# A change to a kernel

A Trainium2 kernel in Tile for eight cores. Each change is traced through the code before it is run; then its result is given, and at the end why.

## The inputs

From the reference program:

~~~python
kernel_name = 'mk_conv_attn_hybrid_d2_conv_nhwc384_r4_77bb5d'
~~~

The reference program's inputs, by name, type and shape, before any split over the cores:

~~~text
x: bfloat16 [8, 32, 32, 96]
L0_conv_Wg: bfloat16 [96, 8]
L0_conv_bg: bfloat16 [8]
L0_conv_W1: bfloat16 [8, 96, 384]
L0_conv_b1: bfloat16 [8, 384]
L0_conv_W2: bfloat16 [8, 384, 96]
L0_conv_b2: bfloat16 [8, 96]
L1_attn_w_attn: bfloat16 [288, 96]
L1_attn_b_attn: bfloat16 [288]
L1_attn_w_proj: bfloat16 [96, 96]
L1_attn_b_proj: bfloat16 [96]
L1_ffn_gate_w: bfloat16 [96, 4]
L1_ffn_gate_b: bfloat16 [4]
L1_ffn_w1: bfloat16 [4, 96, 384]
L1_ffn_b1: bfloat16 [4, 384]
L1_ffn_w2: bfloat16 [4, 384, 96]
L1_ffn_b2: bfloat16 [4, 96]
~~~

## The kernel

This version passes the check below.

~~~python
from concourse import bass, mybir
from concourse.masks import make_identity
from concourse.libnrt import PhysicalAddress, get_dma_mask_from_physical, logical_to_physical_core_id
BF = mybir.dt.bfloat16
F32 = mybir.dt.float32
ACTF = mybir.ActivationFunctionType
ALU = mybir.AluOpType
AX = mybir.AxisListType.X
ENG = mybir.EngineType
def input_shard_spec():
    return {"x": (("core_a", "core_b", "hbm"), None, None, None)}
def kernel(tc, ins, outs):
    nc = tc.nc
    out = outs[0]
    P = 128
    D = 96
    HID = 384
    C = 8
    NE0 = 8
    NE1 = 4
    H = 6
    ins = {k: v[tuple(slice(None) for _ in v.shape)] for k, v in ins.items()}
    out = out[tuple(slice(None) for _ in out.shape)]
    with (
        tc.tile_pool(name="w", bufs=1) as wp,
        tc.tile_pool(name="work", bufs=2) as work,
        tc.tile_pool(name="hbuf", bufs=6) as hp,
        tc.tile_pool(name="pbig", bufs=2, space=bass.MemoryType.PSUM) as pbig,
        tc.tile_pool(name="py", bufs=3, space=bass.MemoryType.PSUM) as py,
        tc.tile_pool(name="psm", bufs=1, space=bass.MemoryType.PSUM) as psm,
        tc.manual_schedule(engines={ENG.Activation, ENG.DVE}),
    ):
        def sm(shape, dt=F32, name="sm"):
            return psm.tile(shape, dt, tag="sm", name=name)
        def yb(shape, dt=F32, name="yb"):
            return py.tile(shape, dt, tag="yb", name=name)
        def mm(o, lhsT, rhs, start=True, stop=True, **kw):
            return nc.tensor.matmul(o, lhsT, rhs, start=start, stop=stop, **kw)
        def blockmask(nblk, per, name):
            t = wp.tile([nblk * per, nblk, D], BF, name=name)
            nc.gpsimd.memset(t[:].rearrange("p a b -> p (a b)").bitcast(F32), 1.0019378662109375)
            nc.gpsimd.affine_select(
                out=t[:], in_=t[:], compare_op=ALU.is_ge, fill=0.0, base=0,
                pattern=[[-per, nblk], [0, D]], channel_multiplier=1,
            )
            nc.gpsimd.affine_select(
                out=t[:], in_=t[:], compare_op=ALU.is_ge, fill=0.0, base=per - 1,
                pattern=[[per, nblk], [0, D]], channel_multiplier=-1,
            )
            return t
        def ones_rows(t, eng):
            eng.memset(t[D : t.shape[0], :].bitcast(F32), 1.0019378662109375)
        x_tok = wp.tile([P, C, D], BF, name="x_tok")
        xf = ins["x"].rearrange("b h w d -> (b h w) d")
        nc.sync.dma_start(out=x_tok[:, 0:4, :], in_=xf[0:512].rearrange("(p c) d -> p c d", c=4))
        nc.scalar.dma_start(
            out=x_tok[:, 4:8, :].rearrange("p (a c) d -> p a c d", a=2),
            in_=xf[512:1024].rearrange("(a p c) d -> p a c d", a=2, c=2),
        )
        w1 = wp.tile([P, NE0, HID], BF, name="w1")
        w1v = ins["L0_conv_W1"].rearrange("e d f -> d e f")
        ones = wp.tile([P, 1], BF, name="ones")
        nc.vector.memset(ones[:], 1.0)
        tbl = wp.tile([P, 1], BF, name="tbl")
        mhalf = wp.tile([P, 8], F32, name="mhalf")
        nc.vector.memset(mhalf[:], -0.5)
        g3 = wp.tile([D, 32, 3], F32, name="g3")
        nc.vector.memset(g3[:], 1.0 / 3072.0)
        nc.vector.memset(w1[D:P].rearrange("p e f -> p (e f)").bitcast(F32), 0.0)
        nc.scalar.dma_start(out=w1[D : D + 1, :, :], in_=ins["L0_conv_b1"].unsqueeze(0))
        wg0 = wp.tile([D + 1, NE0], BF, name="wg0")
        nc.scalar.dma_start(out=wg0[0:D, :], in_=ins["L0_conv_Wg"][:, :])
        nc.sync.dma_start(out=w1[0:D, 0:2, :], in_=w1v[:, 0:2, :])
        nc.scalar.dma_start(out=wg0[D : D + 1, :], in_=ins["L0_conv_bg"].unsqueeze(0))
        nc.scalar.activation(tbl[:], ones[:], ACTF.Gelu)
        w2 = wp.tile([P, NE0, 3, D], BF, name="w2")
        w2v = ins["L0_conv_W2"].rearrange("e (p g) o -> p e g o", g=3)
        nc.scalar.dma_start(out=w2[:, 0:4], in_=w2v[:, 0:4])
        nc.sync.dma_start(out=w1[0:D, 2:8, :], in_=w1v[:, 2:8, :])
        nc.sync.dma_start(out=w2[:, 4:8], in_=w2v[:, 4:8])
        wat = wp.tile([D, 4, D], BF, name="wat")
        nc.sync.dma_start(out=wat[:, 0:3, :], in_=ins["L1_attn_w_attn"].rearrange("(s r) d -> r s d", s=3))
        nc.sync.dma_start(out=wat[:, 3, :], in_=ins["L1_attn_w_proj"][:, :])
        b2r = wp.tile([C * NE0, D], BF, name="b2r")
        nc.sync.dma_start(
            out=b2r[:], in_=ins["L0_conv_b2"].unsqueeze(0).to_broadcast([C, NE0, D])
        )
        waT = wp.tile([D + 1, 4, D], BF, name="waT")
        nc.sync.dma_start(out=waT[D : D + 1, 0:3, :], in_=ins["L1_attn_b_attn"].rearrange("(o s r) -> o s r", o=1, s=3))
        nc.sync.dma_start(out=waT[D : D + 1, 3, :], in_=ins["L1_attn_b_proj"].unsqueeze(0))
        wg1 = wp.tile([D + 1, NE1], BF, name="wg1")
        nc.sync.dma_start(out=wg1[0:D, :], in_=ins["L1_ffn_gate_w"][:, :])
        nc.sync.dma_start(out=wg1[D : D + 1, :], in_=ins["L1_ffn_gate_b"].unsqueeze(0))
        xnT = wp.tile([P, C * P], BF, name="xnT")
        ones_rows(xnT, nc.vector)
        x2T = wp.tile([P, C * P], BF, name="x2T")
        f1 = wp.tile([P, NE1, HID], BF, name="f1")
        nc.vector.memset(f1[D:P].rearrange("p e f -> p (e f)").bitcast(F32), 0.0)
        nc.sync.dma_start(out=f1[0:D, :, :], in_=ins["L1_ffn_w1"].rearrange("e d f -> d e f"))
        nc.sync.dma_start(out=f1[D : D + 1, :, :], in_=ins["L1_ffn_b1"].unsqueeze(0))
        f2 = wp.tile([P, NE1, 3, D], BF, name="f2")
        nc.sync.dma_start(out=f2[:], in_=ins["L1_ffn_w2"].rearrange("e (p g) o -> p e g o", g=3))
        fb2r = wp.tile([4 * NE1, D], BF, name="fb2r")
        nc.sync.dma_start(
            out=fb2r[:], in_=ins["L1_ffn_b2"].unsqueeze(0).to_broadcast([4, NE1, D])
        )
        ones_rows(x2T, nc.vector)
        ident = wp.tile([P, P], BF, name="ident")
        make_identity(nc, ident[:])
        nc.gpsimd.affine_select(
            out=g3[:], in_=g3[:], compare_op=ALU.is_ge, fill=0.0, base=0,
            pattern=[[-3, 32], [0, 3]], channel_multiplier=1,
        )
        nc.gpsimd.affine_select(
            out=g3[:], in_=g3[:], compare_op=ALU.is_ge, fill=0.0, base=2,
            pattern=[[3, 32], [0, 3]], channel_multiplier=-1,
        )
        b2blk = blockmask(C, NE0, "b2blk")
        fb2blk = blockmask(4, NE1, "fb2blk")
        warm = yb([P, 512], F32, "warm")
        for _ in range(5):
            mm(warm[:], ones[:].to_broadcast([P, P]), ones[:].to_broadcast([P, 512]))
        gram = sm([D, D + 1], F32, "gram")
        for i in range(8):
            xc = x_tok[:, i, :]
            mm(gram[:, 0:D], xc, xc, start=(i == 0), stop=(i == 7), skip_group_check=True)
            mm(gram[:, D : D + 1], xc, ones[:], start=False, stop=(i == 7), skip_group_check=True)
        xT_ps = yb([D, C * P], BF, "xT_ps")
        for i in range(8):
            nc.tensor.transpose(xT_ps[:, i * P : (i + 1) * P], x_tok[:, i, :], ident[:])
        junk = work.tile([D, D], F32, name="junk")
        st = work.tile([D, 3], F32, name="st")
        nc.vector.scalar_tensor_tensor(
            out=junk[:], in0=gram[:, 0:D], scalar=1.0, in1=ident[0:D, 0:D],
            op0=ALU.mult, op1=ALU.mult, accum_out=st[:, 1:2],
        )
        nc.vector.tensor_copy(out=st[:, 0:1], in_=gram[:, D : D + 1])
        nc.vector.tensor_scalar(out=st[:, 2:3], in0=gram[:, D : D + 1], scalar1=-1.0, scalar2=None, op0=ALU.mult)
        gst_ps = sm([D, 3], F32, "gst_ps")
        mm(gst_ps[:], g3[:].rearrange("p a b -> p (a b)"), st[:])
        for _ in range(4):
            mm(warm[:], ones[:].to_broadcast([P, P]), ones[:].to_broadcast([P, 512]))
        gst = work.tile([D, 3], F32, name="gst")
        nc.vector.tensor_copy(out=gst[:], in_=gst_ps[:])
        gvar = work.tile([D, 2], F32, name="gvar")
        nc.vector.scalar_tensor_tensor(
            out=gvar[:, 0:1], in0=gst[:, 0:1], scalar=gst[:, 2:3], in1=gst[:, 1:2],
            op0=ALU.mult, op1=ALU.add,
        )
        nc.vector.tensor_scalar(
            out=gvar[:, 0:1], in0=gvar[:, 0:1], scalar1=0.0, scalar2=1e-5, op0=ALU.max, op1=ALU.add
        )
        nc.gpsimd.tensor_tensor(out=gvar[:, 1:2], in0=gvar[:, 0:1], in1=mhalf[:D, 0:1], op=ALU.pow)
        for hf in range(2):
            hs = slice(hf * 512, hf * 512 + 512)
            nc.vector.tensor_scalar(
                out=xnT[0:D, hs], in0=xT_ps[:, hs], scalar1=gst[:, 2:3], scalar2=gvar[:, 1:2],
                op0=ALU.add, op1=ALU.mult,
            )
        xlT = wp.tile([D + 1, C * P], BF, name="xlT")
        yT = wp.tile([D + 1, C * P], BF, name="yT")
        va = wp.tile([P, C, H, 17], BF, name="va")
        wqk = wp.tile([D + 1, 2, P], BF, name="wqk")
        cmask = wp.tile([P, P], BF, name="cmask")
        kz = wp.tile([P, H, C * P], BF, name="kz")
        ones_rows(xlT, nc.gpsimd)
        nc.gpsimd.memset(va[:, :, :, 16:17], 1.0)
        nc.gpsimd.memset(wqk[:], 0.0)
        nc.gpsimd.memset(wqk[D : D + 1, 1, 0 : 17 * H].rearrange("p (h d) -> p h d", d=17)[:, :, 0:1], 1.0)
        nc.gpsimd.memset(cmask[:], 1.0)
        nc.gpsimd.affine_select(
            out=cmask[:], in_=cmask[:], compare_op=ALU.is_ge, fill=0.0, base=0,
            pattern=[[1, P]], channel_multiplier=-1,
        )
        nc.gpsimd.memset(kz[:, 0:3].rearrange("p h t -> p (h t)").bitcast(F32), 0.0)
        nc.gpsimd.memset(kz[:, 3:6].rearrange("p h t -> p (h t)").bitcast(F32), 0.0)
        ones_rows(yT, nc.gpsimd)
        acc = wp.tile([P, C, D], F32, name="acc")
        o_sb = wp.tile([P, C, D], BF, name="o_sb")
        gates = {"f": wp.tile([P, C, NE1], F32, name="gf")}
        def top2(lg, nch, E, name):
            m1 = work.tile([P, nch], F32, name=name + "m1")
            nc.vector.tensor_reduce(out=m1[:], in_=lg[:], axis=AX, op=ALU.max)
            l2 = work.tile([P, nch, E], F32, name=name + "l2")
            nc.vector.tensor_tensor(
                out=l2[:], in0=lg[:], in1=m1[:].unsqueeze(2).to_broadcast([P, nch, E]), op=ALU.is_ge
            )
            nc.vector.scalar_tensor_tensor(
                out=l2[:], in0=l2[:], scalar=-3.0e38, in1=lg[:], op0=ALU.mult, op1=ALU.add
            )
            m2 = work.tile([P, nch], F32, name=name + "m2")
            nc.vector.tensor_reduce(out=m2[:], in_=l2[:], axis=AX, op=ALU.max)
            mask = work.tile([P, nch, E], F32, name=name + "mask")
            nc.vector.tensor_tensor(
                out=mask[:], in0=lg[:], in1=m2[:].unsqueeze(2).to_broadcast([P, nch, E]), op=ALU.is_ge
            )
            return m1, m2, mask
        def top2_steps(lg, nch, E, name):
            m1 = work.tile([P, nch], F32, name=name + "m1")
            nc.vector.tensor_reduce(out=m1[:], in_=lg[:], axis=AX, op=ALU.max)
            yield 1
            l2 = work.tile([P, nch, E], F32, name=name + "l2")
            nc.vector.tensor_tensor(
                out=l2[:], in0=lg[:], in1=m1[:].unsqueeze(2).to_broadcast([P, nch, E]), op=ALU.is_ge
            )
            nc.vector.scalar_tensor_tensor(
                out=l2[:], in0=l2[:], scalar=-3.0e38, in1=lg[:], op0=ALU.mult, op1=ALU.add
            )
            m2 = work.tile([P, nch], F32, name=name + "m2")
            nc.vector.tensor_reduce(out=m2[:], in_=l2[:], axis=AX, op=ALU.max)
            yield 1
            mask = work.tile([P, nch, E], F32, name=name + "mask")
            nc.vector.tensor_tensor(
                out=mask[:], in0=lg[:], in1=m2[:].unsqueeze(2).to_broadcast([P, nch, E]), op=ALU.is_ge
            )
            return m1, m2, mask
        def conv_gates():
            lp = sm([P, C, NE0], F32, "lp")
            for c in range(C):
                mm(lp[:, c, :], xnT[0 : D + 1, c * P : (c + 1) * P], wg0[:])
            lg = work.tile([P, C, NE0], F32, name="clg")
            nc.vector.tensor_copy(out=lg[:], in_=lp[:])
            m1, m2, mask = top2(lg, C, NE0, "c")
            s = work.tile([P, C], F32, name="cs")
            nc.vector.tensor_tensor(out=s[:], in0=m1[:], in1=m2[:], op=ALU.add)
            d = work.tile([P, C, NE0], F32, name="cd")
            nc.vector.scalar_tensor_tensor(
                out=d[:], in0=s[:].unsqueeze(2).to_broadcast([P, C, NE0]), scalar=-0.5, in1=lg[:],
                op0=ALU.mult, op1=ALU.add,
            )
            t = work.tile([P, C, NE0], F32, name="ct")
            nc.scalar.activation(t[:], d[:], ACTF.Tanh)
            nc.vector.tensor_scalar(out=t[:], in0=t[:], scalar1=0.5, scalar2=0.5, op0=ALU.mult, op1=ALU.add)
            g = work.tile([P, C, NE0], F32, name="cg")
            nc.vector.tensor_tensor(out=g[:], in0=t[:], in1=mask[:], op=ALU.mult)
            gates["c"] = g
        def conv_bias():
            g = gates["c"]
            gb = work.tile([P, C * NE0], BF, name="cgb")
            nc.vector.tensor_copy(out=gb[:], in_=g[:].rearrange("p c e -> p (c e)"))
            nc.vector.tensor_tensor(
                out=b2blk[:], in0=b2blk[:], in1=b2r[:].unsqueeze(1).to_broadcast([C * NE0, C, D]), op=ALU.mult
            )
            nc.vector.tensor_tensor(
                out=fb2blk[:], in0=fb2blk[:], in1=fb2r[:].unsqueeze(1).to_broadcast([4 * NE1, 4, D]), op=ALU.mult
            )
            yield 3
            gp = sm([C * NE0, P], BF, "gp")
            nc.tensor.transpose(gp[:], gb[:], ident[:])
            gT = work.tile([C * NE0, P], BF, name="cgT")
            nc.vector.tensor_copy(out=gT[:], in_=gp[:])
            yield 2
            for hf in range(2):
                ap = sm([P, 4, D], F32, "ap")
                mm(ap[:], gT[:], b2blk[:, hf * 4 : hf * 4 + 4, :])
                bc = wp.tile([P, 4, D], F32, name="bc%d" % hf)
                if hf == 0:
                    nc.vector.tensor_copy(out=bc[:], in_=ap[:])
                    nc.gpsimd.tensor_tensor(out=acc[:, 0:4], in0=acc[:, 0:4], in1=bc[:], op=ALU.add)
                else:
                    nc.vector.tensor_tensor(out=bc[:], in0=ap[:], in1=x_tok[:, 4:8], op=ALU.add)
                    gates["bc"] = bc
                yield 1
        def wprep():
            wtp = sm([D, 4, D], BF, "wtp")
            for s in range(4):
                nc.tensor.transpose(wtp[:, s, :], wat[:, s, :], ident[:D, :D])
            nc.vector.tensor_copy(out=waT[0:D], in_=wtp[:])
            wv = waT[:, 0:2, :].rearrange("p s (h d) -> p s h d", d=16)
            wo = wqk[:, :, 0 : 17 * H].rearrange("p s (h d) -> p s h d", d=17)
            nc.vector.tensor_scalar(
                out=wo[:, 0, :, 1:17], in0=wv[:, 0], scalar1=0.25, scalar2=None, op0=ALU.mult
            )
            nc.vector.tensor_copy(out=wo[:, 1, :, 1:17], in_=wv[:, 1])
            yield 1
        def layernorm(s0, n, dst, name, gaps):
            stt = work.tile([P, n, 6], F32, name=name + "st")
            mvv = work.tile([P, n, 2], F32, name=name + "mv")
            for c in range(n):
                nc.vector.bn_stats(out=stt[:, c, :], in_=acc[:, s0 + c, :])
                if c == 1 and n > 2:
                    yield 1
            for c in range(n):
                nc.vector.bn_aggr(out=mvv[:, c, :], in_=stt[:, c, :])
            ve = work.tile([P, n], F32, name=name + "ve")
            nc.vector.tensor_scalar(out=ve[:], in0=mvv[:, :, 1], scalar1=1e-5, scalar2=None, op0=ALU.add)
            rs = work.tile([P, n], F32, name=name + "rs")
            nc.gpsimd.tensor_tensor(out=rs[:], in0=ve[:], in1=mhalf[:, 0:n], op=ALU.pow)
            yield gaps[0]
            xn = work.tile([P, n, D], BF, name=name + "xn")
            for c in range(n):
                nc.vector.tensor_scalar(
                    out=xn[:, c, :], in0=acc[:, s0 + c, :], scalar1=mvv[:, c, 0:1], scalar2=rs[:, c : c + 1],
                    op0=ALU.subtract, op1=ALU.mult,
                )
                if c == 1 and n > 2:
                    yield 1
            yield gaps[1]
            tp = sm([D, n, P], BF, name + "tp")
            for c in range(n):
                nc.tensor.transpose(tp[:, c, :], xn[:, c, :], ident[:])
            nc.vector.tensor_copy(out=dst, in_=tp[:])
            yield gaps[2]
        qf = wp.tile([P, C * P], BF, name="qf")
        kf = wp.tile([17 * H, C * P], BF, name="kf")
        def qkv(c0, n, gaps):
            hs = slice(c0 * P, (c0 + n) * P)
            yield from layernorm(c0, n, xlT[0:D, hs].rearrange("d (p c) -> d c p", c=n), "l1", gaps)
            qp = sm([P, n * P], F32, "qp")
            mm(qp[:], wqk[:, 0, :], xlT[:, hs])
            nc.vector.tensor_copy(out=qf[:, hs], in_=qp[:])
            yield 1
            kp = sm([P, n * P], F32, "kp")
            mm(kp[:], wqk[:, 1, :], xlT[:, hs])
            nc.vector.tensor_copy(out=kf[:, hs], in_=kp[0 : 17 * H, :])
            for h in range(H):
                rs = slice(17 * h, 17 * h + 17)
                nc.sync.dma_start(out=kz[rs, h, hs], in_=kf[rs, hs])
            yield 1
            vp = sm([P, n, D], F32, "vp")
            for c in range(n):
                cc = c0 + c
                mm(vp[:, c, :], xlT[:, cc * P : (cc + 1) * P], waT[:, 2, :])
            nc.vector.tensor_copy(
                out=va[:, c0 : c0 + n, :, 0:16],
                in_=vp[:].rearrange("p c (h d) -> p c h d", h=H),
            )
            yield 1
        def moe_units(s0, n, E, xT, w1t, w2t, gkey, last):
            ts = slice(s0 * P, (s0 + n) * P)
            w = n * P
            per = 1024 // w
            cur = {}
            def make(t):
                items = [divmod(per * t + i, 3) for i in range(per)]
                def produce():
                    hps = pbig.tile([P, 1024], F32, tag="big", name="hps")
                    for i, (e, f) in enumerate(items):
                        wv = w1t[:, e, :].rearrange("p (q g) -> p g q", g=3)
                        mm(hps[:, i * w : i * w + w], wv[:, f, :], xT[:, ts])
                    h = hp.tile([P, 1024], BF, tag="h", name="h")
                    nc.scalar.activation(h[:], hps[:], ACTF.Gelu)
                    cur[t] = h
                def consume():
                    h = cur.pop(t)
                    g = gates[gkey]
                    for i, (e, f) in enumerate(items):
                        if f == 0:
                            cur["y"] = yb([P, n, D], F32, "y")
                        y = cur["y"]
                        for c in range(n):
                            mm(y[:, c, :], h[:, i * w + c * P : i * w + (c + 1) * P], w2t[:, e, f, :],
                               start=(f == 0 and c == 0), stop=(f == 2), skip_group_check=True)
                        if f < 2:
                            continue
                        an = acc[:, s0 : s0 + n]
                        if e < E - 1 and not (last and s0):
                            tmp = work.tile([P, n, D], F32, tag="tmp", bufs=4, name="tmp")
                            nc.vector.tensor_tensor(
                                out=tmp[:], in0=y[:],
                                in1=g[:, s0 : s0 + n, e : e + 1].to_broadcast([P, n, D]), op=ALU.mult,
                            )
                            src = an
                            if not last and e == 0:
                                src = x_tok[:, 0:4] if s0 == 0 else gates["bc"][:, s0 - 4 : s0 - 4 + n]
                            nc.gpsimd.tensor_tensor(out=an, in0=tmp[:], in1=src, op=ALU.add)
                            continue
                        dst = o_sb if last and e == E - 1 else acc
                        for c in range(n):
                            nc.vector.scalar_tensor_tensor(
                                out=dst[:, s0 + c, :], in0=y[:, c, :], scalar=g[:, s0 + c, e : e + 1],
                                in1=acc[:, s0 + c, :], op0=ALU.mult, op1=ALU.add,
                            )
                return produce, consume
            return [make(t) for t in range(E * 3 // per)]
        o_tiles = {}
        def att_units(c0, n, order):
            cur = {"first": True}
            units = []
            banks = []
            for js in order:
                for h in range(H):
                    for j in js:
                        q0 = max(c0, j)
                        w = (c0 + n - q0) * P
                        if not banks or banks[-1][0] + w > 512:
                            banks.append([0, []])
                        banks[-1][1].append((j, h, q0, w, banks[-1][0]))
                        banks[-1][0] += w
            def make(bb):
                total = sum(b[0] for b in bb)
                items = [(j, h, q0, w, o + 512 * i) for i, b in enumerate(bb) for (j, h, q0, w, o) in b[1]]
                assert all(b[0] == 512 for b in bb[:-1])
                key = (bb[0][1][0][0], bb[0][1][0][1], c0)
                def produce():
                    s_ps = pbig.tile([P, 1024], F32, tag="big", name="s_ps")
                    for j, h, q0, w, o in items:
                        mm(s_ps[:, o : o + w], kz[:, h, j * P : (j + 1) * P], qf[:, q0 * P : q0 * P + w])
                    p = hp.tile([P, 1024], BF, tag="h", name="p")
                    nc.scalar.activation(p[:, 0:total], s_ps[:, 0:total], ACTF.Exp)
                    cur[key] = p
                def consume():
                    p = cur.pop(key)
                    diag = [o for j, h, q0, w, o in items if j >= c0]
                    while diag:
                        k = 1
                        if len(diag) > 1:
                            d = diag[1] - diag[0]
                            while k < len(diag) and diag[k] - diag[k - 1] == d:
                                k += 1
                        if k > 1:
                            if d >= P and diag[0] + d * k <= 1024:
                                pv = p[:, diag[0] : diag[0] + d * k].rearrange("p (k d) -> p k d", d=d)[:, :, 0:P]
                            else:
                                k = 1
                        if k == 1:
                            pv = p[:, diag[0] : diag[0] + P].unsqueeze(1)
                        nc.vector.tensor_tensor(
                            out=pv, in0=pv, in1=cmask[:].unsqueeze(1).to_broadcast([P, k, P]), op=ALU.mult
                        )
                        diag = diag[k:]
                    if cur["first"]:
                        o_tiles[c0] = yb([P, n, H, 17], F32, "o_ps")
                    o_ps = o_tiles[c0]
                    for j, h, q0, w, o in items:
                        for c in reversed(range(q0, c0 + n)):
                            mm(o_ps[:, c - c0, h, :], p[:, o + (c - q0) * P : o + (c - q0 + 1) * P], va[:, j, h, :],
                               start=cur["first"], stop=(j == c), skip_group_check=True)
                            cur["first"] = False
                return produce, consume
            for i in range(0, len(banks), 2):
                units.append(make(banks[i : i + 2]))
            return units
        def att_finish(c0, n, gaps):
            ts = slice(c0 * P, (c0 + n) * P)
            sl = slice(c0, c0 + n)
            o_ps = o_tiles[c0]
            rden = work.tile([P, n, H], F32, name="rden")
            nc.vector.reciprocal(out=rden[:], in_=o_ps[:, :, :, 16])
            y = work.tile([P, n, D], BF, name="yn")
            nc.vector.tensor_tensor(
                out=y[:].rearrange("p c (h d) -> p c h d", h=H), in0=o_ps[:, :, :, 0:16],
                in1=rden[:].unsqueeze(3).to_broadcast([P, n, H, 16]), op=ALU.mult,
            )
            yield gaps[0]
            tp = sm([D, n * P], BF, "ytp")
            for c in range(n):
                nc.tensor.transpose(tp[:, c * P : (c + 1) * P], y[:, c, :], ident[:])
            nc.vector.tensor_copy(out=yT[0:D, ts], in_=tp[:])
            yield gaps[1]
            pp = sm([P, n, D], F32, "pp")
            yv = yT[:, ts].rearrange("d (p c) -> d c p", c=n)
            for c in range(n):
                mm(pp[:, c, :], yv[:, c, :], waT[:, 3, :])
            nc.vector.tensor_tensor(out=acc[:, sl], in0=acc[:, sl], in1=pp[:], op=ALU.add)
            yield from layernorm(
                c0, n, x2T[0:D, ts].rearrange("d (c p) -> d c p", c=n), "l2", gaps[2]
            )
        def ffn_gates(c0, n, gaps):
            sl = slice(c0, c0 + n)
            lp = sm([P, n, NE1], F32, "flg")
            for c in range(n):
                mm(lp[:, c, :], x2T[0 : D + 1, (c0 + c) * P : (c0 + c + 1) * P], wg1[:])
            lg = work.tile([P, n, NE1], F32, name="flgs")
            nc.vector.tensor_copy(out=lg[:], in_=lp[:])
            gen = top2_steps(lg, n, NE1, "f")
            m1, m2, mask = yield from gen
            d = work.tile([P, n, NE1], F32, name="fd")
            nc.vector.tensor_tensor(
                out=d[:], in0=lg[:], in1=m1[:].unsqueeze(2).to_broadcast([P, n, NE1]), op=ALU.subtract
            )
            yield gaps[0]
            t = work.tile([P, n, NE1], F32, name="ft")
            nc.scalar.activation(t[:], d[:], ACTF.Tanh, scale=0.5)
            yield gaps[1]
            den = work.tile([P, n, NE1], F32, name="fden")
            nc.vector.tensor_scalar(out=den[:], in0=t[:], scalar1=-1.0, scalar2=1.0, op0=ALU.mult, op1=ALU.add)
            nc.vector.reciprocal(out=den[:], in_=den[:])
            ex = work.tile([P, n, NE1], F32, name="fex")
            nc.vector.scalar_tensor_tensor(
                out=ex[:], in0=t[:], scalar=1.0, in1=den[:], op0=ALU.add, op1=ALU.mult
            )
            z = work.tile([P, n], F32, name="fz")
            nc.vector.tensor_reduce(out=z[:], in_=ex[:], axis=AX, op=ALU.add)
            yield gaps[2]
            g = work.tile([P, n, NE1], F32, name="fg")
            nc.vector.tensor_tensor(out=g[:], in0=ex[:], in1=mask[:], op=ALU.mult)
            sg = work.tile([P, n], F32, name="fs")
            nc.vector.tensor_reduce(out=sg[:], in_=g[:], axis=AX, op=ALU.add)
            nc.vector.scalar_tensor_tensor(
                out=sg[:], in0=z[:], scalar=1e-9, in1=sg[:], op0=ALU.mult, op1=ALU.add
            )
            nc.vector.reciprocal(out=sg[:], in_=sg[:])
            nc.vector.tensor_tensor(
                out=gates["f"][:, sl], in0=g[:], in1=sg[:].unsqueeze(2).to_broadcast([P, n, NE1]), op=ALU.mult
            )
            gb = work.tile([P, n * NE1], BF, name="fgb")
            nc.vector.tensor_copy(out=gb[:], in_=gates["f"][:, sl].rearrange("p c e -> p (c e)"))
            yield gaps[3]
            gp = sm([n * NE1, P], BF, "fgp")
            nc.tensor.transpose(gp[:], gb[:], ident[:])
            gt = work.tile([n * NE1, P], BF, name="fgT")
            nc.vector.tensor_copy(out=gt[:], in_=gp[:])
            yield 1
            ap = sm([P, n, D], F32, "fap")
            mm(ap[:], gt[:], fb2blk[0 : n * NE1, 0:n, :])
            nc.vector.tensor_tensor(out=acc[:, sl], in0=acc[:, sl], in1=ap[:], op=ALU.add)
            yield 1
        units = []
        starts = []
        for u in (
            moe_units(0, 4, NE0, xnT, w1, w2, "c", False),
            moe_units(4, 2, NE0, xnT, w1, w2, "c", False),
            moe_units(6, 2, NE0, xnT, w1, w2, "c", False),
            att_units(0, 4, [[0], [1, 3], [2]]),
            att_units(4, 2, [[0], [1], [2], [3], [4], [5]]),
            att_units(6, 2, [[0], [1], [2], [3], [4], [5], [6], [7]]),
            moe_units(0, 4, NE1, x2T, f1, f2, "f", True),
            moe_units(4, 2, NE1, x2T, f1, f2, "f", True),
            moe_units(6, 2, NE1, x2T, f1, f2, "f", True),
        ):
            starts.append(len(units))
            units += u
        n = len(units)
        starts.append(n)
        bg = [
            (3, conv_bias(), 11, None),
            (2, wprep(), 10, None),
            (starts[1], qkv(0, 4, [2, 2, 1]), starts[3], None),
            (starts[2], qkv(4, 2, [2, 1, 1]), starts[4], None),
            (starts[3], qkv(6, 2, [2, 1, 1]), starts[5], None),
            (starts[4], att_finish(0, 4, [1, 1, [2, 2, 1]]), starts[6], None),
            (starts[4], ffn_gates(0, 4, [1, 1, 1, 1]), starts[6], 5),
            (starts[5], att_finish(4, 2, [1, 1, [2, 1, 1]]), starts[7], None),
            (starts[5], ffn_gates(4, 2, [1, 1, 1, 1]), starts[7], 7),
            (starts[6] - 1, att_finish(6, 2, [1, 1, [2, 1, 1]]), starts[8], None),
            (starts[6], ffn_gates(6, 2, [1, 1, 1, 1]), starts[8] + 3, 9),
        ]
        skips = [0] * len(bg)
        done = set()
        LOOK = 3
        for u in range(LOOK):
            units[u][0]()
        conv_gates()
        for t in range(n):
            for i, b in enumerate(bg):
                if b[2] == t + LOOK:
                    for _ in b[1]:
                        pass
                    done.add(i)
            if t + LOOK < n:
                units[t + LOOK][0]()
            units[t][1]()
            budget = 2 if starts[3] <= t < starts[6] else 1
            for i, b in enumerate(bg):
                if b[0] <= t and i not in done and (b[3] is None or b[3] in done):
                    if skips[i] > 0:
                        skips[i] -= 1
                    elif budget:
                        budget -= 1
                        r = next(b[1], None)
                        if r is None:
                            done.add(i)
                        else:
                            skips[i] = r - 1
        every = wp.tile([P, 7, C, D], BF, name="every")
        ov = out.rearrange("r h w d -> r (h w) d")
        groups = [(0, 4), (4, 2), (6, 2)]
        with tc.collective(replica_groups=[list(range(8))], shared_outs=[every[:]], sems=3) as cc:
            for arm in tc.SwitchCoreId([ENG.Pool, ENG.SP], n=128):
                rank = arm.logical % 8
                base = arm.logical - rank
                phys0 = logical_to_physical_core_id(base, 0)
                if rank:
                    pa = PhysicalAddress.from_phys(phys0)
                    mask = get_dma_mask_from_physical(int(arm) % 128, phys0)
                    for k, (c0, n) in enumerate(groups):
                        cc.remote_dma(
                            every[:, rank - 1, c0 : c0 + n, :], o_sb[:, c0 : c0 + n, :], remote_sem=cc.sems[k],
                            pid=pa.pnc, routing_id=pa.rid, dma_engine_mask=mask,
                        )
                else:
                    cc.wait_entry_barrier(synchronizes=[every[:]])
                    total = sum(
                        bin(get_dma_mask_from_physical(logical_to_physical_core_id(base + r, 0), phys0)).count("1")
                        for r in range(1, 8)
                    )
                    for k, (c0, n) in enumerate(groups):
                        ts = slice(c0 * P, (c0 + n) * P)
                        nc.sync.dma_start(
                            out=ov[0, ts].rearrange("(p c) d -> p c d", c=n), in_=o_sb[:, c0 : c0 + n, :]
                        )
                        cc.wait_inc(cc.sems[k], total, acquire=[every[:, :, c0 : c0 + n, :]])
                        nc.sync.dma_start(
                            out=ov[1:8, ts].rearrange("r (p c) d -> p r c d", c=n), in_=every[:, :, c0 : c0 + n, :]
                        )
~~~

## The check

Each version is built for the chip and then run in the instruction-level simulator with its race detector on. The run must end, and the outputs must be finite and agree with the reference within bounds. A version can fail by a data race, a semaphore race, a deadlock, NaN or inf, wrong values, a read of memory that it has not written, or a refusal by the build. The simulator fills memory that was never written with NaN and refuses most reads of bytes that still belong to an earlier tile. Tile gives a tile its slot at its first write; tiles of one tag take their slots in the order in which the code first writes them, while other ready work may be reordered; a deadlock over slots is found when the kernel is built. The race detector takes semaphore waits and drains, with what follows from them, as order. Queue order serves between TensorE's matmuls and transposes, except in the row-tile case below; on another engine it does not order a compute instruction's write after an earlier compute instruction's read, whatever the distance. It also counts as data races, when nothing orders them, two engines on one PSUM bank and 32-partition quadrant, reads included; two matmuls from different row tiles of one tiling mode into one bank and quadrant; and two Pool instructions in which different Q7 cores both read or both write the same 16 partitions, the cores being counted from each operand's start partition. A wait on an engine's compute instruction covers its earlier compute instructions. Most reads of SBUF or PSUM bytes last written under another tensor's name are refused, padding included.

## Change 1, to the kernel above

~~~diff
--- before.py
+++ after.py
@@ -355,6 +355,14 @@
                             continue
                         an = acc[:, s0 : s0 + n]
                         if e < E - 1 and not (last and s0):
+                            if not last and e == E - 2:
+                                part = work.tile([P, n, D], F32, tag="part", bufs=2, name="part")
+                                nc.vector.tensor_tensor(
+                                    out=part[:], in0=y[:],
+                                    in1=g[:, s0 : s0 + n, e : e + 1].to_broadcast([P, n, D]), op=ALU.mult,
+                                )
+                                cur["part"] = part
+                                continue
                             tmp = work.tile([P, n, D], F32, tag="tmp", bufs=4, name="tmp")
                             nc.vector.tensor_tensor(
                                 out=tmp[:], in0=y[:],
@@ -364,6 +372,15 @@
                             if not last and e == 0:
                                 src = x_tok[:, 0:4] if s0 == 0 else gates["bc"][:, s0 - 4 : s0 - 4 + n]
                             nc.gpsimd.tensor_tensor(out=an, in0=tmp[:], in1=src, op=ALU.add)
+                            continue
+                        if not last:
+                            part = cur["part"]
+                            for c in range(n):
+                                nc.vector.scalar_tensor_tensor(
+                                    out=part[:, c, :], in0=y[:, c, :], scalar=g[:, s0 + c, e : e + 1],
+                                    in1=part[:, c, :], op0=ALU.mult, op1=ALU.add,
+                                )
+                            nc.vector.tensor_tensor(out=an, in0=an, in1=part[:], op=ALU.add)
                             continue
                         dst = o_sb if last and e == E - 1 else acc
                         for c in range(n):
@@ -523,22 +540,22 @@
             units += u
         n = len(units)
         starts.append(n)
+        LOOK = 2
         bg = [
             (3, conv_bias(), 11, None),
             (2, wprep(), 10, None),
-            (starts[1], qkv(0, 4, [2, 2, 1]), starts[3], None),
-            (starts[2], qkv(4, 2, [2, 1, 1]), starts[4], None),
-            (starts[3], qkv(6, 2, [2, 1, 1]), starts[5], None),
+            (starts[1], qkv(0, 4, [2, 1, 1]), starts[3], None),
+            (starts[2] + 2, qkv(4, 2, [2, 1, 1]), starts[4], None),
+            (starts[3] + 2, qkv(6, 2, [2, 1, 1]), starts[5], None),
             (starts[4], att_finish(0, 4, [1, 1, [2, 2, 1]]), starts[6], None),
             (starts[4], ffn_gates(0, 4, [1, 1, 1, 1]), starts[6], 5),
             (starts[5], att_finish(4, 2, [1, 1, [2, 1, 1]]), starts[7], None),
             (starts[5], ffn_gates(4, 2, [1, 1, 1, 1]), starts[7], 7),
             (starts[6] - 1, att_finish(6, 2, [1, 1, [2, 1, 1]]), starts[8], None),
-            (starts[6], ffn_gates(6, 2, [1, 1, 1, 1]), starts[8] + 3, 9),
+            (starts[6], ffn_gates(6, 2, [1, 1, 1, 1]), starts[8] + LOOK, 9),
         ]
         skips = [0] * len(bg)
         done = set()
-        LOOK = 3
         for u in range(LOOK):
             units[u][0]()
         conv_gates()
@@ -551,13 +568,11 @@
             if t + LOOK < n:
                 units[t + LOOK][0]()
             units[t][1]()
-            budget = 2 if starts[3] <= t < starts[6] else 1
             for i, b in enumerate(bg):
                 if b[0] <= t and i not in done and (b[3] is None or b[3] in done):
                     if skips[i] > 0:
                         skips[i] -= 1
-                    elif budget:
-                        budget -= 1
+                    else:
                         r = next(b[1], None)
                         if r is None:
                             done.add(i)
~~~

### Trace

**Step 1. Hunks in order.**
- Hunk 1, in `consume`: a new branch for `not last and e == E - 2`. It writes a `part` tile (pool `work`, tag `part`, 2 bufs, [128, n, 96] F32) from `y` (PSUM, tag `yb`) and `g`.
- Hunk 2, in `consume`: for `not last` at the last expert, `scalar_tensor_tensor` updates `part` in place, then a DVE add of `part` into `acc`.
- Hunk 3: `LOOK = 2` moves above `bg` (it was 3). The starts of two `qkv` entries move by 2, one gap goes from 2 to 1, and the last deadline becomes `starts[8] + LOOK`.
- Hunk 4: `budget` goes, so every eligible background generator advances in each trip. Tags touched through this: `sm`, `yb` and the `work` names.

**Step 2. Which (e, last, s0) takes which branch.** With `last` false, E is 8. For e = 0..5 the old `tmp` path with the Pool add runs. For e = 6 `part` is written and `continue` follows. For e = 7 the first condition is false, `if not last:` is taken and it ends in `continue`. With `last` true, `not last and e == E - 2` is false, so e = 0..2 at s0 = 0 take `tmp`, and e = 3, or every e at s0 > 0, falls to `dst`. The FFN path is untouched.

**Step 3. Is `cur["part"]` written before it is read, and by the same group?** `cur` is one dictionary per `moe_units` call. For n = 4, per = 2: unit 10 has items 20 and 21, (6,2) and (7,0), so `part` is written there. Unit 11 has (7,1) and (7,2) and reads it. For n = 2, per = 4: unit 5 of the group has (6,2), (7,0), (7,1), (7,2), so write and read fall in one `consume`, in that order. The e = 6 write covers all of [P, n, D]. The in-place loop covers c = 0..n-1. Keys are integers, "y" and "part", so none clash. No unwritten byte is read.

**Step 4. Are the operands legal?** `part` = `y` (one PSUM input) × `g` (SBUF broadcast). `scalar_tensor_tensor` has `y` in PSUM, `part` in SBUF and a [P,1] F32 scalar. The final add has two SBUF inputs, both starting at partition 0. The Trainium skill's VectorE page warns about two SBUF inputs in different quadrants, and its PSUM page allows at most one PSUM tensor input. Both hold. Input and output of the in-place operations are the same elements, not a shifted overlap.

**Step 5. Does the sum stay right?** `acc` gets e = 0..5 from Pool, plus the bias add from `conv_bias` for chunks 0..3. The DVE add `an = an + part` contributes experts 6 and 7. Each term appears once. The DVE add reads what Pool last wrote, and the dependency on those tile bytes draws a semaphore. Only the rounding order differs.

**Step 6. Slots of `part`.** Three groups make three tiles. Each is last read by its own DVE add, which stands before the next group's e = 6 on DVE, so two slots suffice. Growth is 2 × 1536 B. The large SBUF items (`kz` 12288, `every` 10752, six `h` of 2048, `w1` 6144) leave the total near half of the usable space.

**Step 7. Unit numbers.** Conv: 12, 6, 6. Attention (0,4): 15 banks, 8 units. (4,2): 17 banks, 9 units. (6,2): 23 banks, 12 units. FFN: 6, 3, 3. So `starts` = 0, 12, 18, 24, 32, 41, 53, 59, 62, 65.

**Step 8. Is every background result written in time with LOOK 2?**
- `conv_bias`: t = 3, 6, 8, then flushed at t = 9 (`b[2] == t + LOOK`, 11). `acc[:, 0:4]` was first written at `consume` 1, and the bias add comes at t = 8. `gates["bc"]` exists at t = 9, and its first reader is unit 12.
- `wprep`: t = 2, before `qkv`.
- `qkv(0,4)`: t = 12, 13, 15, 16, 17, 18, 19, 20, ended at 21. Its first reader, unit 24, is produced at t = 22.
- `qkv(4,2)`: starts at 20, after `consume` 17 finished chunks 4 and 5, and ends at 27. Unit 32 is produced at t = 30.
- `qkv(6,2)`: 26 to 33. Unit 41 is produced at t = 39.

The later starts cost nothing in order.

**Step 9. The attention and FFN generators without `budget`.**
- Entry 5 runs t = 32..40 and ends at 41. Entry 6 then starts in the same trip, since `done` is updated first, and ends at 49. Unit 53 is produced at t = 51.
- Entry 7 runs 41..47 and entry 8 runs 47..55. Unit 59 is produced at t = 57.
- Entry 9 starts at 52, after `consume(52)` in the same trip, and ends at 58. `x2T` for unit 62 is written at 57 and read at t = 60.
- Entry 10 starts at 58, reaches its tanh segment at 61, and is flushed at t = 62 (deadline 64) before `units[62]` is consumed.

So `gates["f"]` and the `fap` add precede their readers.

**Step 10. Can several generators in one trip jam the single `sm` slot?** Each `sm` tile (`gp`, `ap`, `wtp`, `tp`, `qp`, `kp`, `vp`, `pp`, `lp`) is allocated, written and copied out between two yields. No `sm` tile lives across a yield, so interleaving keeps write, read, release in code order. No cycle arises.

**Step 11. Work tags across yields, with DVE held in written order.** Tags `l1…` are held by at most two `qkv` generators (overlap at t = 20 and 26). Tags `l2…` belong to entries 5, 7 and 9, at 34..40, 43..46 and 54..57, so they do not overlap. Tags `f…` overlap for entries 6 and 8 only at 47 and 48. Two buffers cover every case.

**Step 12. `yb` with three slots, and `h`.** `o_ps` for c0 = 0 lives from `consume` 24 to t = 32, c0 = 4 from 32 to 41, c0 = 6 from 41 to 52. At most two are live, and FFN `y` tiles begin at 53. At e = 6, `y` is released by the DVE multiply before the e = 7 `y` needs more. With LOOK 2, three `h` tiles are live against six buffers, fewer than before.

**Step 13. Names and last uses.** `LOOK` is defined before `bg` uses it. `budget` has no reader left. The collective code still reads `o_sb` after its last writes.

**Step 14. Weighing.** No fault was found. The riskiest new access is the DVE add of `part` into `acc`, which follows Pool adds to the same bytes. It is closed by the tracked dependency of `in0=an` on the Pool output `out=an`, and `qkv` reads `acc` only at `starts[1]` or later. What remains is unseen scheduler behaviour over slots. The forecast is a pass.

Verdict before the run: it passes the check (chance of passing: 91 in 100).

### Result

The version passed the check.

## Why change 1 passed

A near version read memory that it had not written, or went out of bounds:

~~~text
concourse.bass_interp.WorkerFailure: Worker process crashed during simulation: 1 (exit code 1), 2 (exit code 1), 3 (exit code 1), 4 (exit code 1), 5 (exit code 1), 6 (exit code 1), 7 (exit code 1), 8 (exit code 1)
Worker 1 raised RuntimeError: Attempt to read data for sbuf tensor gf_242 (id: 38) accessed memory that's uninitialized
(The other workers' errors are in this exception's `raised`, and on stderr.)
~~~

From that version to this one:

~~~diff
--- before.py
+++ after.py
@@ -541,4 +541,5 @@
         n = len(units)
         starts.append(n)
+        LOOK = 2
         bg = [
             (3, conv_bias(), 11, None),
@@ -552,9 +553,8 @@
             (starts[5], ffn_gates(4, 2, [1, 1, 1, 1]), starts[7], 7),
             (starts[6] - 1, att_finish(6, 2, [1, 1, [2, 1, 1]]), starts[8], None),
-            (starts[6], ffn_gates(6, 2, [1, 1, 1, 1]), starts[8] + 3, 9),
+            (starts[6], ffn_gates(6, 2, [1, 1, 1, 1]), starts[8] + LOOK, 9),
         ]
         skips = [0] * len(bg)
         done = set()
-        LOOK = 2
         for u in range(LOOK):
             units[u][0]()
~~~

The order of the last gate write and its reader could break most easily. The rule, from the code: a generator is flushed in the trip where `b[2] == t + LOOK`, before that trip's `units[t][1]()`, while ordinary steps come after it.

The starts are 0, 12, 18, 24, 32, 41, 53, 59, 62, 65. `ffn_gates(6, 2, ...)` waits for entry 9, which ends at t = 58, so its segments fall at 58, 59, 60 and 61 (tanh). The write of `gates["f"][:, sl]` is the sixth segment, which ordinary stepping would reach only at t = 63. Unit 62 holds (0,0), (0,1), (0,2), (1,0), so its `consume` at t = 62 reads the chunk 6 and 7 gates.

With `starts[8] + LOOK`, 64, the flush comes at t = 62, ahead of that `consume`. The near version kept `starts[8] + 3`, 65, with `LOOK = 2`, so the flush came at t = 63, one trip late. The message names `gf_242` as uninitialized, and `gates["f"]` is the tile named `gf`. In the kernel before the change, the same `+ 3` met `LOOK = 3` and gave t = 62.

The `qkv` and `att_finish` deadlines name units that need their data when produced, so `t + LOOK` already fits them. The two earlier `ffn_gates` deadlines, `starts[6]` and `starts[7]`, would flush at least two trips before the `consume` that reads their gates, and `conv_bias` and `wprep` end before their first readers.

On a chip. No chip run of this version is shown, and a pass in the simulator leaves that open.

The trace in hindsight. The forecast was right. Step 9 decided it: "flushed at t = 62 (deadline 64) before `units[62]` is consumed" is the very order that the near version lost. Steps 7 to 9 recount correctly. Step 14 named the `part` add into `acc` as the riskiest access, while the near run shows that the deadline was tight by one trip; the order of the `part` add against Pool is tracked, as the trace said. The doubt over "unseen scheduler behaviour over slots" was a guess; this run settles it for the build and the simulator only.

To carry over. When a look-ahead constant changes, recompute the flush trip of every deadline tested against it, and for those whose data is needed at consumption rather than at production, check that the deadline is no later than the reading unit's number plus that constant.
